# A change to a kernel

A Trainium2 kernel in raw Bass. Each change is traced through the code before it is run; then its result is given, and at the end why.

## The inputs

From the reference program:

~~~python
kernel_name = 'mk_recurrent_d2_jaxref_r8_53f242'
~~~

The reference program's inputs, by name, type and shape:

~~~text
L0_attn_x: float32 [8, 512, 128]
L0_attn_Wq: float32 [2, 128, 128]
L0_attn_Wk: float32 [128, 128]
L0_attn_Wv: float32 [128, 128]
L0_attn_Wo: float32 [128, 256]
L0_ffn_router_w: float32 [8, 128]
L0_ffn_w1_w: float32 [8, 512, 128]
L0_ffn_w1_b: float32 [8, 512]
L0_ffn_w2_w: float32 [8, 128, 512]
L0_ffn_w2_b: float32 [8, 128]
L0_ffn_wg_w: float32 [8, 512, 128]
L0_ffn_wg_b: float32 [8, 512]
L1_attn_conv_w: float32 [128, 7]
L1_attn_norm1_w: float32 [128]
L1_attn_norm2_w: float32 [128]
L1_attn_Wdecay: float32 [128, 128]
L1_attn_bdecay: float32 [128]
L1_attn_Wgate: float32 [128, 128]
L1_attn_bgate: float32 [128]
L1_attn_state_scale: float32 []
L1_attn_Wk: float32 [128, 32]
L1_attn_M: float32 [32, 32]
L1_attn_Wmem: float32 [32, 128]
L1_attn_mem_scale: float32 []
L1_attn_Wc: float32 [384, 128]
L1_attn_bc: float32 [128]
L1_attn_Wup: float32 [128, 512]
L1_attn_Wg: float32 [128, 512]
L1_attn_Wdown: float32 [512, 128]
L1_ffn_weight: float32 [128, 128]
L1_ffn_aux_weight1: float32 [128, 128]
L1_ffn_aux_weight2: float32 [128, 128]
L1_ffn_bias: float32 [128]
~~~

## The kernel

This version passes the check below. Parts that the changes do not touch are left out, as marked.

~~~python
from contextlib import ExitStack
import numpy as np
import concourse.bass as bass
from concourse import mybir
F32 = mybir.dt.float32
BF16 = mybir.dt.bfloat16
U32 = mybir.dt.uint32
I32 = mybir.dt.int32
ALU = mybir.AluOpType
ACT = mybir.ActivationFunctionType
AX = mybir.AxisListType
P = 128
NSEQ, SEQ = 8, 512
TPS = SEQ // P
NT = NSEQ * TPS
E, F = 8, 512
FC = F // P
TAPS = 7
PAD = TAPS - 1
SLOT_TILES = 2 * ((2 * NT + E - 1 + 1) // 2)
SLOTS = SLOT_TILES * P
LN_EPS, RMS_EPS = 1e-5, 1e-6
DECAY_LO, DECAY_HI = 0.05, 0.95
CUM_FLOOR = 1e-7
STEPS = [(3, 0), (0, 0), (3, 1), (0, 1), (2, 0), (1, 0), (2, 1), (1, 1)]
NS = len(STEPS)
ROUTE_AFTER = [[0], [], [], [1], [2], [3], [4], [5]]
NB = NSEQ - 2
LOCAL = 4
CONV_PARTS = LOCAL + 1, LOCAL + 2
COMBINE_AFTER = {2: 0, 3: 1, 6: 2, 7: 3}
C_ID, C_MASK, C_LOW, C_RESET, C_TILE, C_THR, C_EXP = 0, 128, 256, 384, 640, 640 + SLOT_TILES, 672 + SLOT_TILES
C_ALL = C_EXP + E
V_N1, V_N2, V_BDEC, V_BGATE, V_BC, V_BF, V_CONV, V_ALL = 0, 1, 2, 3, 4, 5, 6, 6 + TAPS
def build(nc, t, out):
    ctx = ExitStack()
    with ctx:
        def sb(name, shape, dt=F32):
            return ctx.enter_context(nc.sbuf_tensor(name, shape, dt))
        def sem(name):
            return ctx.enter_context(nc.semaphore(name))
        X = sb("X", [P, NT, P])
        XN = sb("XN", [P, NT, P])
        XNT = sb("XNT", [P, NT * P])
        SA = sb("SA", [P, NT, P])
        WGE = sb("WGE", [P, E, F])
        W1E = sb("W1E", [P, E, F])
        W2E = sb("W2E", [P, E, FC, P])
        BGE = XN[:].rearrange("p (e c) d -> p e (c d)", e=E)
        B1E = sb("B1E", [P, E, F])
        B2E = sb("B2E", [P, E, P])
        CST = sb("CST", [P, C_ALL])
        VEC = sb("VEC", [P, V_ALL])
        WQK = sb("WQK", [P, 3, P])
        ROUT = sb("ROUT", [P, E])
        VO = sb("VO", [P, 3, P])
        CVO = sb("CVO", [P, 2, P])
        YO = [sb(f"YO{u}", [P, P]) for u in range(2)]
        ROPE = sb("ROPE", [P, 4, SEQ])
        W3 = sb("W3", [P, 8, P])
        WMT = sb("WMT", [P, 32])
        MWK = sb("MWK", [32, 32 + P])
        WUP = sb("WUP", [P, F])
        WGT = sb("WGT", [P, F])
        WDN = sb("WDN", [P, FC, P])
        SCL = sb("SCL", [P, 2])
        TAPW = sb("TAPW", [P, TAPS, P])
        WST = sb("WST", [P, P])
        GF = sb("GF", [P, P])
        CHN = sb("CHN", [P, 3, P])
        HB = sb("HB", [P, 2])
        BFC = sb("BFC", [P, 3, P], BF16)
        ONB = sb("ONB", [P, P], BF16)
        HALF = sb("HALF", [P, NT])
        MEAN = sb("MEAN", [P, 1])
        MV = sb("MV", [P, NT, 2])
        VE = sb("VE", [P, NT])
        RSTD = sb("RSTD", [P, NT])
        NMR = sb("NMR", [P, NT])
        GATE = sb("GATE", [P, 2, NT])
        SLOT = sb("SLOT", [P, 2, NT], U32)
        TEXP = sb("TEXP", [P, SLOT_TILES], I32)
        ARENA = 9776
        AR = sb("AR", [P, ARENA])
        class Region:
            def __init__(self, over=AR, size=ARENA):
                self.at, self.over, self.size = 0, over, size
            def take(self, *shape):
                n = int(np.prod(shape))
                v = self.over[:, self.at:self.at + n]
                self.at += n
                assert self.at <= self.size, self.at
                if len(shape) == 2:
                    v = v.rearrange("p (a b) -> p a b", a=shape[0])
                if len(shape) == 3:
                    v = v.rearrange("p (a b c) -> p a b c", a=shape[0], b=shape[1])
                return v
        r = Region(W2E[:].rearrange("p e c d -> p (e c d)"), E * F)
        r1 = Region(W1E[:].rearrange("p e f -> p (e f)"), E * F)
        ST = r.take(NT, 6)
        LG = r.take(NT, E)
        MX = r.take(NT, 8)
        IX = r.take(NT, 8).bitcast(U32)
        IXF = r.take(NT, 2)
        SH = r.take(NT, E)
        SUME = r.take(NT)
        DIF = r.take(NT)
        OH = r.take(2, NT * E)
        MB = r.take(NT * E // 2).bitcast(BF16)
        TOT = r.take(E, NT)
        INC = r.take(E, NT)
        EXC = r.take(E, NT)
        CMP = r.take(E, NT)
        TCN = r.take(E)
        CTL = r.take(E)
        BAS = r.take(E)
        POS = r.take(NT, E)
        PIC = r.take(NT, E)
        SLF = r.take(2, NT)
        CM2 = r1.take(SLOT_TILES, E)
        TEF = r1.take(SLOT_TILES)
        ONES = r1.take(E)
        CNT = r1.take(2, NT * E)
        ZERO = r1.take(9 * P)
        rb = Region()
        XB = rb.take(2, SEQ)
        QT, U = [], []
        for u in range(2):
            if u == 1:
                kept_in_c = rb.at
            QT.append([rb.take(SEQ) for _ in range(3)])
            U.append(rb.take(TPS, 2 * P))
        RT1 = rb.take(SEQ)
        RT2 = rb.take(SEQ)
        PR = [rb.take(SEQ) for _ in range(2)]
        PT = [rb.take(SEQ) for _ in range(2)]
        O0 = [rb.take(P) for _ in range(4)]
        NM = rb.take(NS)
        DEN = rb.take(NS)
        RD = rb.take(NS)
        rc = Region()
        rc.at = kept_in_c
        XG = [rc.take(P) for _ in range(2)]
        XT = [rc.take(P) for _ in range(2)]
        ZB = [rc.take(F) for _ in range(2)]
        TB = [rc.take(F) for _ in range(2)]
        HT = [rc.take(F) for _ in range(2)]
        free = [w[:, e, :] for w in (WGE, B1E) for e in range(E)]
        def take():
            return free.pop(0)
        XNT1 = take()
        DEC = take()
        GTE = take()
        STA = take()
        MIX = take()
        SQR = take()
        H2 = take()
        G1 = take()
        OF = take()
        LOC = take()
        CLP = take()
# ... lines 162 to 168 left out
        UU = W1E[:, 0:FC, :]
        SIL = W1E[:, FC:FC + 2, :]
        HP1 = W2E[:].rearrange("p e c d -> p (e c d)")[:, 0:PAD + SEQ]
        CUM = W2E[:].rearrange("p e c d -> p (e c d)")[:, 2 * SEQ:3 * SEQ + 1]
        Y0 = XN
        Y1 = XNT[:].rearrange("p (n d) -> p n d", d=P)
        B = [ctx.enter_context(nc.psum_tensor(f"bank{i}", [P, 512], F32)) for i in range(8)]
        slots_x = nc.dram_tensor("slots_x", [SLOTS, P], F32, kind="Internal").ap()
        slots_y = nc.dram_tensor("slots_y", [SLOTS, P], F32, kind="Internal").ap()
# ... lines 178 to 244 left out
        d_y1, d_mo, d_g0, d_sg, d_x1, d_mv, d_r, d_xn, d_tr, d_xnt, d_ht = (
            sem(n) for n in ("d_y1", "d_mo", "d_g0", "d_sg", "d_x1", "d_mv", "d_r", "d_xn", "d_tr", "d_xnt", "d_ht"))
        d_dg, d_td, d_tg, d_cum, d_w, d_v, d_sta, d_comb, d_taps, d_mix, d_sq, d_ss, d_sse, d_rs, d_bc, d_h2 = (
            sem(n) for n in ("d_dg", "d_td", "d_tg", "d_cum", "d_w", "d_v", "d_sta", "d_comb", "d_taps", "d_mix",
                             "d_sq", "d_ss", "d_sse", "d_rs", "d_bc", "d_h2"))
        d_f1, d_fg, d_g, d_u, d_sil, d_uu, d_dn, d_s, d_of, d_ot, d_out, d_st = (
# ... lines 251 to 255 left out
        d_loc0 = sem("d_loc0")
        d_loc = sem("d_loc")
        d_dec = sem("d_dec")
        d_pool = sem("d_pool")
# ... lines 260 to 262 left out
        def gate_bank(b):
            return 0 if isinstance(b, int) and b == 0 else 2
# ... lines 265 to 270 left out
        def _(sp):
# ... lines 272 to 276 left out
            for name, dst, count in (("wqk", WQK, ld_attn), ("vo", VO, ld_attn), ("rope", ROPE, ld_attn),
                                     ("vec", VEC, ld_l1), ("w3", W3, ld_l1), ("wmt", WMT, ld_l1)):
                sp.dma_start(dst[:], t[name]).then_inc(count, 16)
            sp.dma_start(MWK[:, 0:32], t["m"]).then_inc(ld_l1, 16)
            sp.dma_start(MWK[:, 32:], t["wkt"]).then_inc(ld_l1, 16)
            sp.dma_start(SCL[:], t["scl"].partition_broadcast(P)).then_inc(ld_l1, 16)
            def stage(b, u):
                sp.dma_start(XB[:, u, :], XNT[:, bass.ds(b * SEQ, SEQ)]).then_inc(xb_ld[u], 16)
# ... lines 285 to 313 left out
            def store_slots(j, u):
                sp.dma_start(slots_y_t[:, bass.ds(j, 1), :], YO[u][:, None, :]).then_inc(c_st[u], 16)
# ... lines 316 to 326 left out
        def _(pool):
# ... lines 328 to 340 left out
            pool.wait_ge(ld_l1, 16 * N_L1)
            pool.tensor_scalar(WST[:], W3[:, 3, :], SCL[:, 0:1], 0.5, ALU.mult, ALU.mult).then_inc(w_ready, 1)
            pool.tensor_scalar(HB[:], VEC[:, V_BDEC:V_BGATE + 1], 0.5, None, ALU.mult).then_inc(w_ready, 1)
            pool.wait_ge(zero_out, 16 * 8)
# ... lines 345 to 360 left out
            pool.wait_ge(c_y, SLOT_TILES)
            def gather(b, lo=0, hi=TPS):
                for n in range(b * TPS + lo, b * TPS + hi):
                    for k, y in ((0, Y0), (1, Y1)):
                        pool.indirect_dma_start(
                            out=y[:, n, :], out_offset=None, in_=slots_y,
                            in_offset=bass.IndirectOffsetOnAxis(ap=SLOT[:, k, n:n + 1], axis=0)).then_inc(d_gat[b], 16)
            own = [0]
            def link(ins):
                own[0] += 1
                ins.then_inc(d_pool, 1)
                pool.wait_ge(d_pool, own[0])
            def front(b):
                tiles = slice(b * TPS, (b + 1) * TPS)
                pool.wait_ge(d_g0, b + 1)
                pool.tensor_tensor(Y0[:, tiles, :], Y0[:, tiles, :], SA[:, tiles, :], ALU.mult).then_inc(d_sg, 1)
            def scales(b):
                pool.wait_ge(d_mv, b + 1)
                link(pool.tensor_scalar(R1, MV1[:, :, 1], LN_EPS, None, ALU.add))
                link(pool.tensor_tensor(R1, R1, HALF[:, 0:TPS], ALU.pow))
                link(pool.tensor_tensor(R2, R1, R1, ALU.mult))
                link(pool.tensor_tensor(R2, R2, MV1[:, :, 1], ALU.mult))
                link(pool.tensor_scalar(R2, R2, RMS_EPS, None, ALU.add))
                link(pool.tensor_tensor(R2, R2, HALF[:, 0:TPS], ALU.pow))
                pool.tensor_tensor(RH, R1, R2, ALU.mult).then_inc(d_r, 1)
            def update(b):
                pool.wait_ge(d_w, b + 1)
                pool.tensor_tensor(GTE, GTE, CLP, ALU.mult).then_inc(d_v, 1)
            def rms(b):
                pool.wait_ge(d_sse, b + 1)
                pool.tensor_tensor(RS, SSE, HALF[:, 0:TPS], ALU.pow).then_inc(d_rs, 1)
            def gathered(b):
                pool.wait_ge(d_gat[b], 16 * 2 * TPS)
                pool.sem_inc(d_got, 1)
# ... lines 395 to 420 left out
        def _(pe):
            pe.wait_ge(ld_const, 16 * N_CONST)
            def router(b):
                pe.wait_ge(a_xnt, b + 1)
                for i in range(TPS):
                    n = b * TPS + i
                    m = n % (NT // 2)
                    mm = pe.matmul(B[6 + 2 * b // NSEQ][:, m * E:(m + 1) * E], XNT[:, n * P:(n + 1) * P], ROUT[:],
                                   start=True, stop=True)
                mm.then_inc(a_lg, 1)
            def transposes(b):
                pe.wait_ge(a_xn, b + 1)
                pe.wait_ge(a_xn2, b + 1)
                if b >= 2:
                    pe.wait_ge(a_xnt, b - 1)
                for i in range(TPS):
                    mm = pe.transpose(B[4 + b % 2][:, i * P:(i + 1) * P], XN[:, b * TPS + i, :], ident)
                mm.then_inc(a_tr, 1)
            def value_output():
                pe.wait_ge(ld_attn, 16 * N_ATTN)
                for h in range(2):
                    mm = pe.matmul(B[2][:, h * P:(h + 1) * P], VO[:, 0, :], VO[:, 1 + h, :], start=True, stop=True)
                mm.then_inc(vo_done, 1)
# ... lines 444 to 458 left out
            def xb_count(b, u):
                return (b - u) * 8 + 16
            def scores(b, u, k):
                i, h = STEPS[k]
                if k == 0:
                    pe.wait_ge(qk_done, 3 * b + 3)
                n = NS * b + k
                if not (isinstance(b, int) and n < 2):
                    pe.wait_ge(exp_done, n - 1)
                bank = B[2 + k % 2]
                pe.matmul(bank[:, 0:(i + 1) * P], QT[u][h][:, i * P:(i + 1) * P], QT[u][2][:, 0:(i + 1) * P],
                          start=True, stop=False)
                pe.matmul(bank[:, i * P:(i + 1) * P], identb, maskb, start=False, stop=True).then_inc(s_full, 1)
            def turn(b, k):
                i, h = STEPS[k]
                n = NS * b + k
                pe.wait_ge(exp_done, n + 1)
                if not (isinstance(b, int) and n < 2):
                    pe.wait_ge(pt_done, n - 1)
                for j in range(i + 1):
                    mm = pe.transpose(B[4 + k % 2][:, j * P:(j + 1) * P], PR[k % 2][:, j * P:(j + 1) * P], ident)
                mm.then_inc(t_done, 1)
# ... lines 481 to 497 left out
            def count():
                pe.wait_ge(r_m, 1)
                pe.wait_ge(one_set, 1)
                pe.wait_ge(prep, 3)
                pe.wait_ge(proj_free, 5)
                pe.matmul(B[0][:, 0:NT * E], lowb, MB, start=True, stop=True)
                pe.matmul(B[0][:, NT * E:2 * NT * E], ONB[:], MB, start=True, stop=True).then_inc(r_cnt, 1)
            def attend(b, u, first=False, last=False):
                for k in range(NS):
                    scores(b, u, k)
# ... lines 508 to 519 left out
            def finish(b):
                turn(b, NS - 1)
                weigh(b, 1, NS - 2)
                weigh(b, 1, NS - 1)
            def composite(step):
                if step == 0:
                    pe.wait_ge(ld_l1, 16 * N_L1)
                    pe.wait_ge(a_xnt, NSEQ)
                    pe.matmul(B[3][0:32, 0:P], WMT[:], W3[:, 4, :], start=True, stop=True).then_inc(w_t1, 1)
                    pe.matmul(B[4][:, 0:P], W3[:, 5, :], W3[:, 6, :], start=True, stop=True).then_inc(w_f1, 1)
                if step == 1:
                    pe.wait_ge(w_c1, 1)
                    pe.matmul(B[3][0:32, P:2 * P], MWK[:, 0:32], CHN[0:32, 0, :], start=True, stop=True
                              ).then_inc(w_t2, 1)
                    pe.wait_ge(w_d1, 1)
                    pe.matmul(B[4][:, P:2 * P], W3[:, 7, :], CHN[:, 2, :], start=True, stop=True).then_inc(w_f2, 1)
                if step == 2:
                    pe.wait_ge(w_c2, 1)
# ... lines 538 to 552 left out
                    project(0, 0, 3)
            pe.wait_ge(w_c3, 1)
            pe.wait_ge(w_gf, 1)
            pe.wait_ge(r_lg, 2)
            attend(0, 0, first=True)
            with pe.Fori(0, NB // 2 - 1) as i:
                attend(i * 2 + 1, 1)
                attend(i * 2 + 2, 0)
            attend(NB - 1, 1)
            finish(NB - 1)
            def c_turn(j, u):
                pe.wait_ge(c_ld[u], (j - u) * 8 + 16)
                if not (isinstance(j, int) and j < 1):
                    pe.wait_ge(c_xt, j)
                pe.transpose(B[0][:, 0:P], XG[u], ident).then_inc(c_tr, 1)
            def c_up(j, u, w, bank, free, full, e, wait):
                if wait:
                    pe.wait_ge(c_xt, j + 1)
                if not (isinstance(j, int) and j < 2):
                    pe.wait_ge(free, j - 1)
                pe.matmul(B[bank + u][:], XT[u], w[:, bass.ds(e, 1), :], start=True, stop=True).then_inc(full, 1)
            def c_hturn(j, u):
                pe.wait_ge(c_hid, j + 1)
                if not (isinstance(j, int) and j < 2):
                    pe.wait_ge(c_ht, j - 1)
                for c in range(FC):
                    mm = pe.transpose(B[5 + u][:, c * P:(c + 1) * P], TB[u][:, c * P:(c + 1) * P], ident)
                mm.then_inc(c_htr, 1)
            def c_down(j, u, e):
                pe.wait_ge(c_ht, j + 1)
                if not (isinstance(j, int) and j < 1):
                    pe.wait_ge(c_yo, j)
                for c in range(FC):
                    mm = pe.matmul(B[7][:, 0:P], HT[u][:, c * P:(c + 1) * P],
                                   W2E[:, bass.ds(e, 1), c, :], start=(c == 0), stop=(c == FC - 1))
                mm.then_inc(c_y, 1)
            e_next, e_this, e_last, e_old = (pe.alloc_register(f"pe_expert_{n}") for n in
                                             ("next", "this", "last", "old"))
            def c_step(j, u, last=False):
                e = pe.snap(e_this, min_val=0, max_val=E - 1)
                e_down = pe.snap(e_old, min_val=0, max_val=E - 1)
                if not last:
                    c_turn(j + 1, 1 - u)
                c_up(j, u, WGE, 1, c_z, c_g, e, True)
                if not last:
                    pe.reg_load(e_next, TEXP[0:1, bass.ds(j + 1, 1)])
                c_up(j, u, W1E, 3, c_t, c_h, e, False)
                if not (isinstance(j, int) and j < 1):
                    c_hturn(j - 1, 1 - u)
                if not (isinstance(j, int) and j < 2):
                    c_down(j - 2, u, e_down)
                pe.reg_mov(e_old, e_last)
                pe.reg_mov(e_last, e_this)
                if not last:
                    pe.reg_mov(e_this, e_next)
            pe.wait_ge(ld_moe, 16 * N_MOE)
            pe.wait_ge(exp_done, NS * NB)
            pe.wait_ge(pt_done, NS * NB)
            pe.wait_ge(o_done, TPS * NB)
            pe.wait_ge(proj_free, 4 * (NB + 1))
            pe.reg_load(e_this, TEXP[0:1, 0:1])
            pe.reg_mov(e_last, e_this)
            pe.reg_mov(e_old, e_this)
            c_turn(0, 0)
            c_step(0, 0)
            c_step(1, 1)
            c_step(2, 0)
            with pe.Fori(1, SLOT_TILES // 2 - 1) as i:
                c_step(i * 2 + 1, 1)
                c_step(i * 2 + 2, 0)
            c_step(SLOT_TILES - 1, 1, last=True)
            c_hturn(SLOT_TILES - 1, 1)
            c_down(SLOT_TILES - 2, 0, pe.snap(e_old, min_val=0, max_val=E - 1))
            c_down(SLOT_TILES - 1, 1, pe.snap(e_last, min_val=0, max_val=E - 1))
            def d_turn(b):
                pe.wait_ge(d_xn, b + 1)
                if not (isinstance(b, int) and b == 0):
                    pe.wait_ge(d_xnt, b)
                    pe.wait_ge(d_ht, b)
                if isinstance(b, int) and b == 0:
                    pe.wait_ge(proj_free, 4 * NSEQ)
                elif isinstance(b, int) and b == 1:
                    pe.wait_ge(d_tg, 1)
                for i in range(TPS):
                    pe.transpose(B[0][:, i * P:(i + 1) * P], XN1[:, i, :], ident)
                for i in range(TPS):
                    mm = pe.transpose(B[1][:, i * P:(i + 1) * P], HS1[:, i, :], ident)
                mm.then_inc(d_tr, 1)
            def d_gates(b):
                pe.wait_ge(d_ht, b + 1)
                bank = gate_bank(b)
                if bank == 0:
                    pe.wait_ge(d_xnt, 1)
                else:
                    pe.wait_ge(d_tg, b)
                    if not (isinstance(b, int) and b == 1):
                        pe.wait_ge(d_sil, FC * (b - 1))
                        pe.wait_ge(d_uu, FC * (b - 1))
                pe.matmul(B[bank][:], W3[:, 0, :], HP1[:, PAD:], start=True, stop=True)
                pe.matmul(B[bank + 1][:], W3[:, 1, :], HP1[:, PAD:], start=True, stop=True).then_inc(d_dg, 1)
            def d_conv(b, lo, hi):
                if lo == LOCAL and not (isinstance(b, int) and b == 0):
                    pe.wait_ge(d_mix, b)
                for j in range(lo, hi):
                    pe.matmul(B[4][:], TAPW[:, j, :], HP1[:, j:j + SEQ], start=(j == LOCAL), stop=False)
                if hi == TAPS:
                    pe.wait_ge(d_loc, (LOCAL - 1) * (b + 1))
                    pe.matmul(B[4][:], W3[:, 2, :], LOC, start=False, stop=False).then_inc(d_taps, 1)
            def d_state(b):
                pe.wait_ge(d_sta, b + 1)
                pe.matmul(B[4][:], WST[:], STA, start=False, stop=True).then_inc(d_comb, 1)
            def d_ffn1(b):
                pe.wait_ge(d_xnt, b + 1)
                if not (isinstance(b, int) and b == 0):
                    pe.wait_ge(d_uu, FC * b)
                pe.matmul(B[6][:], GF[:], XNT1, start=True, stop=True).then_inc(d_f1, 1)
            def d_squares(b):
                pe.wait_ge(d_sq, b + 1)
                if not (isinstance(b, int) and b == 0):
                    pe.wait_ge(d_s, b)
                for i in range(TPS):
                    mm = pe.matmul(B[7][:, i:i + 1], SQR[:, i * P:(i + 1) * P], MEAN[:], start=True, stop=True)
                mm.then_inc(d_ss, 1)
            def d_roots(b):
                pe.wait_ge(d_rs, b + 1)
                for i in range(TPS):
                    mm = pe.matmul(B[7][:, i * P:(i + 1) * P], RS[:, i:i + 1].broadcast_to([P, P]), ident,
                                   start=True, stop=True)
                mm.then_inc(d_bc, 1)
            def d_up(b, c, last=False):
                n = FC * b + c
                if c == 0:
                    pe.wait_ge(d_h2, b + 1)
                    if not (isinstance(b, int) and b == 0):
                        pe.wait_ge(d_out, b)
                elif c == 1:
                    if not last:
                        pe.wait_ge(d_tg, b + 2)
                else:
                    pe.wait_ge(d_sil, n - 1)
                pe.matmul(B[5 - 3 * (c % 2)][:], WGT[:, c * P:(c + 1) * P], H2, start=True, stop=True
                          ).then_inc(d_g, 1)
                if c == 0:
                    pe.wait_ge(d_act, b + 1)
                elif c > 1:
                    pe.wait_ge(d_uu, n - 1)
                pe.matmul(B[6 - 3 * (c % 2)][:], WUP[:, c * P:(c + 1) * P], H2, start=True, stop=True
                          ).then_inc(d_u, 1)
            def d_down(b, c):
                pe.wait_ge(d_uu, FC * b + (c + 1))
                mm = pe.matmul(B[7][:], WDN[:, c, :], UU[:, c, :], start=(c == 0), stop=(c == FC - 1))
                if c == FC - 1:
                    mm.then_inc(d_dn, 1)
            def d_back(b):
                pe.wait_ge(d_of, b + 1)
                pe.wait_ge(d_sil, FC * b + FC)
                for i in range(TPS):
                    mm = pe.transpose(B[5][:, i * P:(i + 1) * P], OF[:, i * P:(i + 1) * P], ident)
                mm.then_inc(d_ot, 1)
            def d_step(b, first=False, last=False):
                d_conv(b, CONV_PARTS[1], TAPS)
                d_state(b)
                if not last:
                    d_turn(b + 1)
                if not first:
                    d_back(b - 1)
                d_squares(b)
                if not last:
                    d_gates(b + 1)
                    d_conv(b + 1, LOCAL, CONV_PARTS[0])
                d_roots(b)
                d_ffn1(b)
                if not last:
                    d_conv(b + 1, *CONV_PARTS)
                d_up(b, 0)
                d_up(b, 1, last)
                d_down(b, 0)
                d_up(b, 2)
                d_down(b, 1)
                d_up(b, 3)
                d_down(b, 2)
                d_down(b, 3)
            pe.wait_ge(c_yo, SLOT_TILES)
            pe.wait_ge(c_ht, SLOT_TILES)
            pe.wait_ge(ld_up, 16 * N_UP)
            pe.wait_ge(w_ready, 3)
            pe.wait_ge(prep, 3)
            attend(NB, 0, first=True)
            attend(NB + 1, 1, last=True)
            finish(NB + 1)
            pe.wait_ge(exp_done, NS * NSEQ)
            pe.wait_ge(pt_done, NS * NSEQ)
            pe.wait_ge(o_done, TPS * NSEQ)
            d_conv(0, LOCAL, CONV_PARTS[1])
            d_step(0, first=True)
            with pe.Fori(1, NSEQ - 1) as b:
                d_step(b)
            d_step(NSEQ - 1, last=True)
            d_back(NSEQ - 1)
        @block.vector
        def _(dve):
            own = [0]
            def link(ins):
                own[0] += 1
                ins.then_inc(dve_own, 1)
                dve.wait_ge(dve_own, own[0])
            def stats(b):
                dve.wait_ge(ld_x[b], 16)
                for n in range(b * TPS, (b + 1) * TPS):
                    s = dve.bn_stats(ST[:, n, :], X[:, n, :])
                link(s)
                for n in range(b * TPS, (b + 1) * TPS):
                    s = dve.bn_aggr(MV[:, n, :], ST[:, n, :])
                s.then_inc(a_mv, 1)
            def normalise(b):
                dve.wait_ge(a_rstd, 2 * b + 1)
                for n in range(b * TPS, b * TPS + 2):
                    s = dve.tensor_scalar(XN[:, n, :], X[:, n, :], MV[:, n, 0:1], RSTD[:, n:n + 1], ALU.subtract,
                                          ALU.mult)
                s.then_inc(a_xn, 1)
            stats(0)
            for b in range(NSEQ):
                if b + 1 < NSEQ:
                    stats(b + 1)
                dve.wait_ge(a_mv, b + 1)
                normalise(b)
            dve.wait_ge(ld_const, 16 * N_CONST)
            dve.tensor_copy(BFC[:].rearrange("p a b -> p (a b)"), CST[:, 0:3 * P]).then_inc(prep, 1)
            def by_expert(v):
                return v.rearrange("p (n e) -> p n e", e=E)
            def top_two(half):
                dve.wait_ge(a_lg, NSEQ // 2 * (half + 1))
                tiles = slice(half * NT // 2, (half + 1) * NT // 2)
                dve.tensor_copy(LG[:, tiles, :], by_expert(B[6 + half][:, 0:NT // 2 * E])).then_inc(r_lg, 1)
                dve.wait_ge(r_lg, half + 1)
                for n in range(NT)[tiles]:
                    s = dve.max(MX[:, n, :], LG[:, n, :])
                link(s)
                for n in range(NT)[tiles]:
                    s = dve.max_index(IX[:, n, :], MX[:, n, :], LG[:, n, :])
                link(s)
            def route(part):
                if part == 0:
                    dve.tensor_tensor(SH, LG, MX[:, :, 0:1].broadcast_to([P, NT, E]), ALU.subtract)
                    dve.tensor_tensor(DIF, MX[:, :, 1], MX[:, :, 0], ALU.subtract).then_inc(r_sh, 1)
                    link(dve.tensor_copy(IXF, IX[:, :, 0:2]))
                    iexp = CST[:, None, C_EXP:C_EXP + E].broadcast_to([P, NT, E])
                    for k in range(2):
                        s = dve.tensor_tensor(by_expert(OH[:, k, :]), iexp,
                                              IXF[:, :, k:k + 1].broadcast_to([P, NT, E]), ALU.is_equal)
                    link(s)
                    dve.tensor_tensor(MB, OH[:, 0, :], OH[:, 1, :], ALU.add).then_inc(r_m, 1)
                if part == 1:
                    dve.wait_ge(r_exp, 1)
                    link(dve.tensor_reduce(SUME, SH, AX.X, ALU.add))
                    link(dve.reciprocal(GATE[:, 0, :], SUME))
                    dve.tensor_tensor(GATE[:, 1, :], DIF, GATE[:, 0, :], ALU.mult)
                if part == 2:
                    dve.wait_ge(r_cnt_out, 1)
                    link(dve.tensor_copy(TOT, CNT[:, 1, :].rearrange("p (n e) -> p e n", e=E)))
                    link(dve.tensor_tensor_scan(INC.rearrange("p e n -> p (e n)"), CST[:, C_RESET:C_RESET + NT * E],
                                                TOT.rearrange("p e n -> p (e n)"), 0.0, ALU.mult, ALU.add))
                    link(dve.tensor_tensor(EXC, INC, TOT, ALU.subtract))
                if part == 3:
                    link(dve.tensor_tensor(CMP, INC[:, :, NT - 1:NT].broadcast_to([P, E, NT]),
                                           CST[:, None, C_THR:C_THR + NT].broadcast_to([P, E, NT]), ALU.is_gt))
                    link(dve.tensor_reduce(TCN, CMP, AX.X, ALU.add))
                    dve.wait_ge(prep, 3)
                    link(dve.tensor_tensor_scan(CTL, ONES, TCN, 0.0, ALU.mult, ALU.add))
                    link(dve.tensor_tensor(BAS, CTL, TCN, ALU.subtract))
                    link(dve.tensor_scalar(BAS, BAS, float(P), None, ALU.mult))
                if part == 4:
                    link(dve.tensor_tensor(POS, by_expert(CNT[:, 0, :]), EXC.rearrange("p e n -> p n e"), ALU.add))
                    link(dve.tensor_tensor(POS, POS, BAS[:, None, :].broadcast_to([P, NT, E]), ALU.add))
                    for k in range(2):
                        link(dve.tensor_tensor(PIC, POS, by_expert(OH[:, k, :]), ALU.mult))
                        link(dve.tensor_reduce(SLF[:, k, :], PIC, AX.X, ALU.add))
# ... lines 830 to 850 left out
            def combine(b, c):
                k = {0: 2, 1: 3, 2: 6, 3: 7}[c]
                i, _ = STEPS[k]
                dve.wait_ge(pv_done, NS * b + (k + 1))
                dve.wait_ge(rd_done, NS * b + (k + 1))
                dve.wait_ge(o0_done, TPS * b + (c + 1))
                reg = B[6 + k % 2][:, 0:P]
                dve.scalar_tensor_tensor(out=SA[:, bass.ds(b * TPS + i, 1), :].rearrange("p a d -> p (a d)"), in0=reg,
                                         scalar=RD[:, k:k + 1], in1=O0[c], op0=ALU.mult, op1=ALU.add
                                         ).then_inc(o_done, 1)
            def row_max(b, k):
                i, _ = STEPS[k]
                dve.wait_ge(s_full, NS * b + (k + 1))
                dve.tensor_reduce(NM[:, k:k + 1], B[2 + k % 2][:, 0:(i + 1) * P], AX.X, ALU.max,
                                  negate=True).then_inc(max_done, 1)
            def denominator(b, k):
                dve.wait_ge(exp_done, NS * b + (k + 1))
                dve.reciprocal(RD[:, k:k + 1], DEN[:, k:k + 1]).then_inc(rd_done, 1)
            def attend(b, u, first=False, last=False):
                for k in range(NS):
                    row_max(b, k)
# ... lines 872 to 898 left out
            def finish(b):
                denominator(b, NS - 1)
                combine(b, 2)
                combine(b, 3)
# ... lines 903 to 915 left out
            def c_out(j, u, e):
                dve.wait_ge(c_y, j + 1)
                if not (isinstance(j, int) and j < 2):
                    dve.wait_ge(c_st[u], (j - u) * 8)
                dve.tensor_tensor(YO[u][:, None, :], B[7][:, None, 0:P], B2E[:, bass.ds(e, 1), :], ALU.add
                                  ).then_inc(c_yo, 1)
            e_next, e_this, e_last, e_old, e_oldest = (dve.alloc_register(f"dve_expert_{n}") for n in
                                                       ("next", "this", "last", "old", "oldest"))
            def c_step(j, u, last=False):
                first = isinstance(j, int) and j < 2
                e = dve.snap(e_this, min_val=0, max_val=E - 1)
# ... lines 927 to 968 left out
            def tiles(b):
                return bass.ds(b * TPS, TPS)
            def d_front1(b):
                dve.wait_ge(d_y1, b + 1)
                dve.wait_ge(d_got, b + 1)
                for i in range(TPS):
                    n = b * TPS + i
                    y = Y0[:, bass.ds(n, 1), :].rearrange("p a d -> p (a d)")
                    s = dve.scalar_tensor_tensor(out=y, in0=y, scalar=GATE[:, 0, bass.ds(n, 1)],
                                                 in1=Y1[:, bass.ds(n, 1), :].rearrange("p a d -> p (a d)"),
                                                 op0=ALU.mult, op1=ALU.add)
                s.then_inc(d_mo, 1)
            def d_early_gate(b):
                dve.wait_ge(d_th, b + 1)
                y = Y0[:, tiles(b), :]
                dve.scalar_tensor_tensor(out=y, in0=SIL[:, b, :].rearrange("p (i d) -> p i d", d=P), scalar=1.0, in1=y,
                                         op0=ALU.add, op1=ALU.mult).then_inc(d_g0, 1)
            def d_front2(b):
                dve.wait_ge(d_sg, b + 1)
                early = isinstance(b, int) and b < 2
                dve.scalar_tensor_tensor(out=X[:, tiles(b), :], in0=Y0[:, tiles(b), :], scalar=0.5 if early else 1.0,
                                         in1=X[:, tiles(b), :], op0=ALU.mult, op1=ALU.add).then_inc(d_x1, 1)
                dve.wait_ge(d_zero, 3)
                dve.wait_ge(d_x1, b + 1)
                for i in range(TPS):
                    s = dve.bn_stats(ST1[:, i, :], X[:, bass.ds(b * TPS + i, 1), :].rearrange("p a d -> p (a d)"))
                s.then_inc(d_own, 1)
                dve.wait_ge(d_zero, 3)
                if not (isinstance(b, int) and b == 0):
                    dve.wait_ge(d_r, b)
                dve.wait_ge(d_own, b + 1)
                for i in range(TPS):
                    s = dve.bn_aggr(MV1[:, i, :], ST1[:, i, :])
                s.then_inc(d_mv, 1)
            def d_front3(b):
                dve.wait_ge(d_mv, b + 1)
                dve.wait_ge(d_r, b + 1)
                if not (isinstance(b, int) and b == 0):
                    dve.wait_ge(d_tr, b)
                for i in range(TPS):
                    x = X[:, bass.ds(b * TPS + i, 1), :].rearrange("p a d -> p (a d)")
                    dve.tensor_scalar(XN1[:, i, :], x, MV1[:, i, 0:1], R1[:, i:i + 1], ALU.subtract, ALU.mult)
                    s = dve.tensor_scalar(HS1[:, i, :], x, MV1[:, i, 0:1], RH[:, i:i + 1], ALU.subtract, ALU.mult)
                s.then_inc(d_xn, 1)
            def d_decay(b):
                dve.wait_ge(d_td, b + 1)
                dve.tensor_scalar(DEC, DEC, 2 * DECAY_LO - 1, 2 * DECAY_HI - 1, ALU.max, ALU.min).then_inc(d_dec, 1)
                dve.wait_ge(d_dec, 2 * b + 1)
                dve.tensor_scalar(DEC, DEC, 0.5, 0.5, ALU.mult, ALU.add).then_inc(d_dec, 1)
            def d_cumulate(b):
                dve.wait_ge(d_dec, 2 * b + 2)
                dve.tensor_tensor_scan(CUM[:, 1:], DEC, ZERO1, 1.0, ALU.mult, ALU.add).then_inc(d_cum, 1)
            def d_update(b):
                dve.wait_ge(d_tg, b + 1)
                dve.scalar_tensor_tensor(out=GTE, in0=GTE, scalar=1.0, in1=HP1[:, PAD:], op0=ALU.add, op1=ALU.mult)
                dve.wait_ge(d_cum, b + 1)
                dve.tensor_scalar(CLP, CUM[:, 0:SEQ], 1.0 / CUM_FLOOR, 1.0, ALU.mult, ALU.min).then_inc(d_w, 1)
            def d_scan(b):
                dve.wait_ge(d_v, b + 1)
                if not (isinstance(b, int) and b == 0):
                    dve.wait_ge(d_comb, b)
                dve.tensor_tensor_scan(STA, GTE, DEC, 0.0, ALU.add, ALU.mult).then_inc(d_sta, 1)
            def d_mixed(b):
                dve.wait_ge(d_comb, b + 1)
                dve.scalar_tensor_tensor(out=MIX, in0=B[4][:], scalar=VEC[:, V_BC:V_BC + 1], in1=XNT1, op0=ALU.add,
                                         op1=ALU.add).then_inc(d_mix, 1)
            def d_meansq(b):
                dve.wait_ge(d_ss, b + 1)
                if not (isinstance(b, int) and b == 0):
                    dve.wait_ge(d_rs, b)
                dve.tensor_scalar(SSE, B[7][:, 0:TPS], RMS_EPS, None, ALU.add).then_inc(d_sse, 1)
            def d_local(b, j):
                dve.wait_ge(d_loc0, b + 1)
                if not (isinstance(b, int) and b == 0 and j == 1):
                    dve.wait_ge(d_loc, (LOCAL - 1) * b + (j - 1))
                dve.scalar_tensor_tensor(out=LOC, in0=HP1[:, j:j + SEQ], scalar=VEC[:, V_CONV + j:V_CONV + j + 1],
                                         in1=LOC, op0=ALU.mult, op1=ALU.add).then_inc(d_loc, 1)
            def d_h2_of(b):
                dve.wait_ge(d_bc, b + 1)
                dve.wait_ge(d_mix, b + 1)
                dve.scalar_tensor_tensor(out=H2, in0=B[7][:], scalar=VEC[:, V_N2:V_N2 + 1], in1=MIX, op0=ALU.mult,
                                         op1=ALU.mult).then_inc(d_h2, 1)
            def d_gated(b, c):
                n = FC * b + c
                dve.wait_ge(d_u, n + 1)
                dve.wait_ge(d_sil, n + 1)
                dve.tensor_tensor(UU[:, c, :], B[6 - 3 * (c % 2)][:], SIL[:, c % 2, :], ALU.mult).then_inc(d_uu, 1)
            def d_sum(b):
                dve.wait_ge(d_dn, b + 1)
                if not (isinstance(b, int) and b == 0):
                    dve.wait_ge(d_ot, b)
                dve.tensor_tensor(OF, B[7][:], MIX, ALU.add).then_inc(d_s, 1)
                dve.wait_ge(d_s, b + 1)
                dve.wait_ge(d_fg, b + 1)
                dve.tensor_tensor(OF, OF, G1, ALU.mult).then_inc(d_of, 1)
            def d_add(b):
                dve.wait_ge(d_ot, b + 1)
                dve.tensor_tensor(X[:, tiles(b), :], X[:, tiles(b), :], B[5][:].rearrange("p (i d) -> p i d", d=P),
                                  ALU.add).then_inc(d_out, 1)
            def d_step(b, first=False, front=True, last=False):
                d_mixed(b)
                if not first:
                    d_add(b - 1)
                d_meansq(b)
                if not last:
                    d_local(b + 1, 1)
                    d_local(b + 1, 2)
                    d_decay(b + 1)
                d_h2_of(b)
                if front:
                    d_front1(b + 2)
                if not last:
                    d_cumulate(b + 1)
                    d_update(b + 1)
                d_gated(b, 0)
                d_gated(b, 1)
                if front:
                    d_front2(b + 2)
                if not last:
                    d_local(b + 1, 3)
                    d_scan(b + 1)
                d_gated(b, 2)
                d_gated(b, 3)
                if front:
                    d_front3(b + 2)
                d_sum(b)
            dve.wait_ge(c_hid, SLOT_TILES)
            dve.wait_ge(c_htr, SLOT_TILES)
            dve.wait_ge(c_y, SLOT_TILES)
            attend(NB, 0, first=True)
            attend(NB + 1, 1, last=True)
            finish(NB + 1)
            d_decay(0)
            d_cumulate(0)
            d_update(0)
            for j in range(1, LOCAL):
                d_local(0, j)
            d_scan(0)
            d_front3(1)
            d_step(0, first=True)
            with dve.Fori(1, NSEQ - 2) as b:
                d_step(b)
            d_step(NSEQ - 2, front=False)
            d_step(NSEQ - 1, front=False, last=True)
            d_add(NSEQ - 1)
        @block.scalar
        def _(act):
            act.wait_ge(one_set, 1)
            act.activation(MEAN[:], ONB[:, 0:1], ACT.Copy, scale=1.0 / P).then_inc(prep, 1)
            def normalise(b):
                act.wait_ge(ld_x[b], 16)
                act.wait_ge(a_rstd, 2 * b + 2)
                for n in range(b * TPS + 2, (b + 1) * TPS):
                    s = act.activation(XN[:, n, :], X[:, n, :], ACT.Identity, bias=NMR[:, n:n + 1],
                                       scale=RSTD[:, n:n + 1])
                s.then_inc(a_xn2, 1)
            def transposed(b):
                act.wait_ge(a_tr, b + 1)
                act.activation(XNT[:, b * SEQ:(b + 1) * SEQ], B[4 + b % 2][:], ACT.Copy).then_inc(a_xnt, 1)
            for b in range(NSEQ):
                normalise(b)
                if b >= 1:
                    transposed(b - 1)
            transposed(NSEQ - 1)
            act.wait_ge(ld_l1, 16 * N_L1)
            act.wait_ge(w_t1, 1)
            act.activation(CHN[0:32, 0, :], B[3][0:32, 0:P], ACT.Copy).then_inc(w_c1, 1)
            act.wait_ge(w_f1, 1)
            act.activation(CHN[:, 2, :], B[4][:, 0:P], ACT.Copy).then_inc(w_d1, 1)
            act.wait_ge(w_t2, 1)
            act.activation(CHN[0:32, 1, :], B[3][0:32, P:2 * P], ACT.Copy).then_inc(w_c2, 1)
            act.wait_ge(w_f2, 1)
            act.activation(GF[:], B[4][:, P:2 * P], ACT.Copy).then_inc(w_gf, 1)
            act.wait_ge(w_t3, 1)
            act.activation(CHN[:, 0, :], B[3][:, 2 * P:3 * P], ACT.Copy, scale=SCL[:, 1:2]).then_inc(w_c3, 1)
            def exponent(b, k):
                i, _ = STEPS[k]
                n = NS * b + k
                act.wait_ge(max_done, n + 1)
                if not (isinstance(b, int) and n < 2):
                    act.wait_ge(t_done, n - 1)
                act.activation(PR[k % 2][:, 0:(i + 1) * P], B[2 + k % 2][:, 0:(i + 1) * P], ACT.Exp,
                               bias=NM[:, k:k + 1], accum_out=DEN[:, k:k + 1]).then_inc(exp_done, 1)
            def turned(b, k):
                i, _ = STEPS[k]
                n = NS * b + k
                act.wait_ge(t_done, n + 1)
                if not (isinstance(b, int) and n < 2):
                    act.wait_ge(pv_done, n - 1)
                act.activation(PT[k % 2][:, 0:(i + 1) * P], B[4 + k % 2][:, 0:(i + 1) * P], ACT.Copy
                               ).then_inc(pt_done, 1)
            def head0(b, c):
                k = {0: 0, 1: 1, 2: 4, 3: 5}[c]
                n = NS * b + k
                act.wait_ge(pv_done, n + 1)
                act.wait_ge(rd_done, n + 1)
                reg = B[6 + k % 2][:, 0:P]
                act.activation(O0[c], reg, ACT.Copy, scale=RD[:, k:k + 1]).then_inc(o0_done, 1)
            def values(b, u):
                act.wait_ge(proj_full, 4 * b + 4)
                act.activation(U[u][:, 0:2, :], B[0][:].rearrange("p (i d) -> p i d", i=2), ACT.Copy)
                act.activation(U[u][:, 2:4, :], B[1][:].rearrange("p (i d) -> p i d", i=2), ACT.Copy
                               ).then_inc(proj_free, 1)
            def attend(b, u, first=False, last=False):
                for k in range(NS):
                    if k in (3, 4):
                        head0(b, k - 3)
                    if k == 7:
                        head0(b, 2)
                    if k == 0 and not first:
                        head0(b - 1, 3)
                    exponent(b, k)
                    if not (first and k == 0):
                        turned(b if k else b - 1, (k - 1) % NS)
                    if isinstance(b, int) and b == 0:
                        if k == 1:
                            act.wait_ge(r_sh, 1)
                            act.activation(SH, SH, ACT.Exp)
                            act.activation(DIF, DIF, ACT.Exp).then_inc(r_exp, 1)
                        if k == 2:
                            act.wait_ge(r_cnt, 1)
                            act.activation(CNT.rearrange("p a b -> p (a b)"), B[0][:], ACT.Copy).then_inc(r_cnt_out, 1)
                    if isinstance(b, int) and b == NB:
                        if k == 5:
                            d_front1(0)
# ... lines 1194 to 1207 left out
            def finish(b):
                turned(b, NS - 1)
                if b == NSEQ - 1:
                    d_gates(0)
                head0(b, 3)
            values(0, 0)
            for j in range(TAPS):
                s = act.activation(TAPW[:, j, :], W3[:, 2, :], ACT.Copy, scale=VEC[:, V_CONV + j:V_CONV + j + 1])
            s.then_inc(w_am, 1)
            attend(0, 0, first=True)
# ... lines 1218 to 1222 left out
            def c_xturned(j, u):
                act.wait_ge(c_tr, j + 1)
                if not (isinstance(j, int) and j < 2):
                    act.wait_ge(c_h, j - 1)
                act.activation(XT[u], B[0][:, 0:P], ACT.Copy).then_inc(c_xt, 1)
            def c_hturned(j, u):
                act.wait_ge(c_htr, j + 1)
                if not (isinstance(j, int) and j < 2):
                    act.wait_ge(c_y, j - 1)
                act.activation(HT[u], B[5 + u][:], ACT.Copy).then_inc(c_ht, 1)
            def c_gelu_of(j, u):
                act.wait_ge(c_z, j + 1)
                act.activation(ZB[u], ZB[u], ACT.Gelu).then_inc(c_gelu, 1)
            def load_slots(j, u):
                act.dma_start(XG[u][:, None, :], slots_x_t[:, bass.ds(j, 1), :]).then_inc(c_ld[u], 16)
            def c_step(j, u, first=False, last=False, load=True):
                if not last:
                    c_xturned(j + 1, 1 - u)
                    if load:
                        load_slots(j + 3, 1 - u)
                c_gelu_of(j, u)
                if not first:
                    c_hturned(j - 1, 1 - u)
# ... lines 1246 to 1255 left out
            with act.Fori(1, SLOT_TILES // 2 - 2) as i:
                c_step(i * 2 + 1, 1)
                c_step(i * 2 + 2, 0)
            c_step(SLOT_TILES - 3, 1, load=False)
            c_step(SLOT_TILES - 2, 0, load=False)
            c_step(SLOT_TILES - 1, 1, last=True)
            c_hturned(SLOT_TILES - 1, 1)
            def d_front1(b):
                act.wait_ge(d_got, b + 1)
                for i in range(TPS):
                    n = b * TPS + i
                    y = Y1[:, bass.ds(n, 1), :].rearrange("p a d -> p (a d)")
                    s = act.activation(y, y, ACT.Copy, scale=GATE[:, 1, bass.ds(n, 1)])
                s.then_inc(d_y1, 1)
            def d_front2(b):
                act.wait_ge(d_mo, b + 1)
                y = Y0[:, bass.ds(b * TPS, TPS), :]
                act.activation(y, y, ACT.Silu).then_inc(d_g0, 1)
            def d_tanh(b):
                act.wait_ge(d_mo, b + 1)
                act.activation(SIL[:, b, :], Y0[:, b * TPS:(b + 1) * TPS, :].rearrange("p i d -> p (i d)"), ACT.Tanh,
                               scale=0.5).then_inc(d_th, 1)
            def d_turned(b):
                act.wait_ge(d_tr, b + 1)
                if not (isinstance(b, int) and b == 0):
                    act.wait_ge(d_taps, b)
                    act.wait_ge(d_dg, b)
                    act.wait_ge(d_w, b)
                act.activation(HP1[:, PAD:], B[1][:], ACT.Copy, scale=VEC[:, V_N1:V_N1 + 1]).then_inc(d_ht, 1)
            def d_local0(b):
                act.wait_ge(d_ht, b + 1)
                if not (isinstance(b, int) and b == 0):
                    act.wait_ge(d_taps, b)
                act.activation(LOC, HP1[:, 0:SEQ], ACT.Copy, scale=VEC[:, V_CONV:V_CONV + 1]).then_inc(d_loc0, 1)
            def d_xturned(b):
                act.wait_ge(d_tr, b + 1)
                if not (isinstance(b, int) and b == 0):
                    act.wait_ge(d_f1, b)
                    act.wait_ge(d_mix, b)
                act.activation(XNT1, B[0][:], ACT.Copy).then_inc(d_xnt, 1)
            def d_gates(b):
                act.wait_ge(d_dg, b + 1)
                if not (isinstance(b, int) and b == 0):
                    act.wait_ge(d_sta, b)
                bank = gate_bank(b)
                act.activation(DEC, B[bank][:], ACT.Tanh, bias=HB[:, 0:1], scale=0.5).then_inc(d_td, 1)
                act.activation(GTE, B[bank + 1][:], ACT.Tanh, bias=HB[:, 1:2], scale=0.5).then_inc(d_tg, 1)
            def d_square(b):
                act.wait_ge(d_mix, b + 1)
                if not (isinstance(b, int) and b == 0):
                    act.wait_ge(d_ss, b)
                act.activation(SQR, MIX, ACT.Square).then_inc(d_sq, 1)
            def d_gate1(b):
                act.wait_ge(d_f1, b + 1)
                if not (isinstance(b, int) and b == 0):
                    act.wait_ge(d_of, b)
                act.activation(G1, B[6][:], ACT.Tanh, bias=VEC[:, V_BF:V_BF + 1]).then_inc(d_act, 1)
            def d_gate1_silu(b):
                act.wait_ge(d_act, b + 1)
                act.activation(G1, G1, ACT.Silu).then_inc(d_fg, 1)
            def d_silu(b, c):
                n = FC * b + c
                act.wait_ge(d_g, n + 1)
                if not (isinstance(n, int) and n < 2):
                    act.wait_ge(d_uu, n - 1)
                act.activation(SIL[:, c % 2, :], B[5 - 3 * (c % 2)][:], ACT.Silu).then_inc(d_sil, 1)
            def d_step(b, front=True, last=False):
                d_square(b)
                if not last:
                    d_turned(b + 1)
                if not last:
                    d_local0(b + 1)
                    d_gates(b + 1)
                if front:
                    d_front1(b + 2)
                d_gate1(b)
                if not last:
                    d_xturned(b + 1)
                d_silu(b, 0)
                if front:
                    d_front2(b + 2)
                d_silu(b, 1)
                d_gate1_silu(b)
                d_silu(b, 2)
                d_silu(b, 3)
# ... lines 1341 to 1349 left out
            with act.Fori(1, NSEQ - 2) as b:
                d_step(b)
            d_step(NSEQ - 2, front=False)
            d_step(NSEQ - 1, front=False, last=True)
_PAIRS_APART = np.concatenate([np.arange(0, P, 2), np.arange(1, P, 2)])
def _rope_tables():
    theta = (np.float32(10000.0) ** (np.float32(-2.0) * np.arange(0, P, 2, dtype=np.float32) / np.float32(P)))
    ang = np.arange(SEQ, dtype=np.float32)[None, :] * np.tile(theta.astype(np.float32), 2)[:, None]
    sign = np.where(np.arange(P) < P // 2, 1.0, -1.0).astype(np.float32)[:, None]
    cos, sin = np.cos(ang), np.sin(ang) * sign
    scale = np.float32(P ** -0.5)
    return np.ascontiguousarray(np.stack([cos, sin, cos * scale, sin * scale], axis=1).astype(np.float32))
def _constants():
    c = np.zeros((P, C_ALL), np.float32)
    r = np.arange(P)
    c[:, C_ID:C_ID + P] = np.eye(P)
    c[:, C_MASK:C_MASK + P] = np.where(r[None, :] > r[:, None], -1e30, 0.0)
    c[:, C_LOW:C_LOW + P] = r[:, None] < r[None, :]
    c[:, C_RESET:C_RESET + NT * E] = np.arange(NT * E) % NT != 0
    c[:, C_TILE:C_TILE + SLOT_TILES] = np.arange(SLOT_TILES)
    c[:, C_THR:C_THR + NT] = P * np.arange(NT)
    c[:, C_EXP:C_EXP + E] = np.arange(E)
    return c
def kernel(**inputs):
# ... lines 1374 to 1376 left out
    def cont(x):
        return np.ascontiguousarray(x)
# ... lines 1379 to 1407 left out
    }
    nc = bacc.Bacc("TRN2", target_bir_lowering=False, num_devices=1)
    t = {k: nc.dram_tensor(f"in_{k}", v.shape, mybir.dt.from_np(v.dtype), kind="ExternalInput").ap()
         for k, v in arrays.items()}
    out = nc.dram_tensor("out", (NSEQ * SEQ, P), F32, kind="ExternalOutput").ap()
# ... lines 1413 to 1416 left out
~~~

## The check

Each version is built for the chip and then run in the instruction-level simulator with its race detector on. The run must end, and the outputs must be finite and agree with the reference within bounds. A version can fail by a data race, a semaphore race, a deadlock, NaN or inf, wrong values, a read of memory that it has not written, or a refusal by the build. The simulator fills memory that was never written with NaN and refuses most reads of bytes that still belong to an earlier tile.

## Change 1, to the kernel above

~~~diff
--- before.py
+++ after.py
@@ -26,7 +26,7 @@
 NS = len(STEPS)
 ROUTE_AFTER = [[0], [], [], [1], [2], [3], [4], [5]]
 NB = NSEQ - 2
-LOCAL = 4
+LOCAL = 5
 CONV_PARTS = LOCAL + 1, LOCAL + 2
 COMBINE_AFTER = {2: 0, 3: 1, 6: 2, 7: 3}
 C_ID, C_MASK, C_LOW, C_RESET, C_TILE, C_THR, C_EXP = 0, 128, 256, 384, 640, 640 + SLOT_TILES, 672 + SLOT_TILES
@@ -655,9 +655,10 @@
                     pe.wait_ge(d_mix, b)
                 for j in range(lo, hi):
                     pe.matmul(B[4][:], TAPW[:, j, :], HP1[:, j:j + SEQ], start=(j == LOCAL), stop=False)
-                if hi == TAPS:
-                    pe.wait_ge(d_loc, (LOCAL - 1) * (b + 1))
-                    pe.matmul(B[4][:], W3[:, 2, :], LOC, start=False, stop=False).then_inc(d_taps, 1)
+            def d_conv_end(b):
+                d_conv(b, CONV_PARTS[1], TAPS)
+                pe.wait_ge(d_loc, (LOCAL - 1) * (b + 1))
+                pe.matmul(B[4][:], W3[:, 2, :], LOC, start=False, stop=False).then_inc(d_taps, 1)
             def d_state(b):
                 pe.wait_ge(d_sta, b + 1)
                 pe.matmul(B[4][:], WST[:], STA, start=False, stop=True).then_inc(d_comb, 1)
@@ -710,18 +711,18 @@
                     mm = pe.transpose(B[5][:, i * P:(i + 1) * P], OF[:, i * P:(i + 1) * P], ident)
                 mm.then_inc(d_ot, 1)
             def d_step(b, first=False, last=False):
-                d_conv(b, CONV_PARTS[1], TAPS)
+                d_conv_end(b)
                 d_state(b)
                 if not last:
                     d_turn(b + 1)
                 if not first:
                     d_back(b - 1)
+                d_ffn1(b)
                 d_squares(b)
                 if not last:
                     d_gates(b + 1)
                     d_conv(b + 1, LOCAL, CONV_PARTS[0])
                 d_roots(b)
-                d_ffn1(b)
                 if not last:
                     d_conv(b + 1, *CONV_PARTS)
                 d_up(b, 0)
@@ -1085,7 +1086,8 @@
                 if front:
                     d_front2(b + 2)
                 if not last:
-                    d_local(b + 1, 3)
+                    for j in range(3, LOCAL):
+                        d_local(b + 1, j)
                     d_scan(b + 1)
                 d_gated(b, 2)
                 d_gated(b, 3)
~~~

### Trace

1. The hunks in order:
   - `LOCAL` goes from 4 to 5, so `CONV_PARTS` goes from (5, 6) to (6, 7). This touches LOC, TAPW, HP1, B[4] and `d_loc`.
   - The `hi == TAPS` tail leaves `d_conv` for a new `d_conv_end(b)` (LOC matmul, B[4], `d_taps`).
   - PE `d_step` calls `d_conv_end(b)`, and `d_ffn1(b)` moves from after `d_roots(b)` to before `d_squares(b)` (B[6], XNT1, `d_f1`, waits on `d_xnt`, `d_uu`).
   - Vector `d_step` loops `for j in range(3, LOCAL)`, so j = 3, 4.

2. Is every tap counted once? LOC starts as tap 0 in `d_local0` and gains j = 1..4. For b=0, `d_conv(0, LOCAL, CONV_PARTS[1])` is range(5, 7): j=5 with start=True, then j=6. For b+1, `d_conv(b + 1, LOCAL, CONV_PARTS[0])` gives j=5 and `d_conv(b + 1, *CONV_PARTS)` gives j=6. `d_conv_end` calls `d_conv(b, 7, 7)`: an empty loop, and lo=7 skips the `d_mix` wait. Seven taps, each once.

3. Would the old tail have fired twice? `d_conv(b+1, 6, 7)` and the opening call now have hi=7, but the tail is out of `d_conv`. `d_taps` therefore rises once per b, from `d_conv_end`: 1 at b=0, 4 at b=3, 8 at b=7. That matches `act.wait_ge(d_taps, b)`.

4. B[4] accumulation: the start=True matmul is j=5, first in both paths. Later ones use start=False: j=6, LOC, then WST with STA. A `first_mm` clears only its own bank and quadrants, by the Trainium skill's PSUM page, and the matmuls between go to other banks. The start for b+1 waits `d_mix` ≥ b+1, after the vector read of B[4]. For b=0, B[4]'s attention reads end with `pt_done` at NS*NSEQ.

5. `d_loc` counts: each b adds 4. At b=0, j=1 skips the wait, then j=2,3,4 wait 1,2,3; PE waits 4. At b=3 the waits are 12,13,14,15 and PE waits 16. At b=7 they are 28..31 and PE waits 32. Vector makes them in order: `range(1, LOCAL)` up front for b=0, and j=1,2 then 3,4 of b+1 within step b. The skill's VectorE page says a same-engine read after write needs a semaphore; the new j=4 read and write of LOC waits for j=3's increment.

6. Operands of the new tap: HP1[:, 4:516] lies inside PAD+SEQ = 518 columns. VEC column V_CONV+4 = 10 is below V_ALL = 13, and all seven TAPW entries are still filled. `d_loc0` ≥ b+1 implies HP1 was written through scalar's `d_ht` wait.

7. Could HP1 or LOC be overwritten under j=4? `d_turned(b)` and `d_local0(b)` wait `d_taps` ≥ b. That increment follows PE's wait for `d_loc` = 4b, so all four reads of the earlier sequence are complete.

8. Can the early `d_ffn1(b)` block? It waits `d_xnt` ≥ b+1 and `d_uu` ≥ 4b. For b<7, `d_turn(b+1)` just before has already waited `d_xnt` ≥ b+1. For b=7, `d_xturned(7)` is in scalar's step 6, needing `d_tr` ≥ 8, `d_f1` ≥ 7 and `d_mix` ≥ 7, all from PE work of step 6 and vector's `d_mixed(6)`. `d_uu` ≥ 4b was already demanded by `d_down(b-1, 3)`. No cycle appears.

9. B[6] under the earlier write: gated reads of b-1 end with `d_uu` ≥ 4b, and `d_gate1(b-1)` ended before `d_up(b-1, 0)` through `d_act`. For b=0, attention's B[6] reads end with `o_done` at 32, since each combine waits its `o0_done`. Next, `d_up(b, 0)` writes B[6] after `d_act` ≥ b+1. Each pair is ordered.

10. Did some consumer rely on `d_f1` meaning that roots were issued? `d_gate1(b)` touches B[6] and G1, with `d_of` ≥ b before overwriting G1. `d_xturned(b+1)` overwrites XNT1, whose readers are `d_ffn1(b)` and `d_mixed(b)`; it waits `d_f1` and `d_mix`, both ≥ b+1, and `d_tr` for B[0]. `d_h2_of` and `d_silu` use `d_bc` and `d_g`. Nothing printed leaned on the old position.

11. Vector's j=4 before `d_scan(b+1)`: its `d_loc0` ≥ b+2 was already met by j=1 in the same step, so it adds delay but no new dependency. Scalar's `d_xturned(0)` call and PE's first `d_gates(0)` are in left-out lines and unchanged by the diff.

12. Weighing: no fault was found. The riskiest access is the early matmul into B[6] by `d_ffn1(b)`, closed by `pe.wait_ge(d_uu, FC * b)` and, at b=0, by `pe.wait_ge(o_done, TPS * NSEQ)`. Tap totals agree, apart from a small rounding-order shift. The forecast is a pass.

Verdict before the run: it passes the check (chance of passing: 93 in 100).

### Result

The version passed the check.

## Why change 1 passed

A near version deadlocked:

~~~text
DeadlockException: Deadlock detected!
simulate(): machine quiescent with 53 timeline(s) still parked — deadlock:
  core 0 I-2139: parked on SemWait { wait: SyncWait { sync_type: semaphore, id: 231, ant_name: Some("d_loc"), wait_mode: sem_ge_imm, wait_value: Some(8), wait_reg: None }, receive_overhead_ns: 29 }
  core 0 I-3566: parked on SemWait { wait: SyncWait { sync_type: semaphore, id: 218, ant_name: Some("d_u"), wait_mode: sem_ge_imm, wait_value: Some(1), wait_reg: None }, receive_overhead_ns: 11 }
[cut]
~~~

From that version to this one:

~~~diff
--- before.py
+++ after.py
@@ -656,7 +656,8 @@
                 for j in range(lo, hi):
                     pe.matmul(B[4][:], TAPW[:, j, :], HP1[:, j:j + SEQ], start=(j == LOCAL), stop=False)
-                if hi == TAPS:
-                    pe.wait_ge(d_loc, (LOCAL - 1) * (b + 1))
-                    pe.matmul(B[4][:], W3[:, 2, :], LOC, start=False, stop=False).then_inc(d_taps, 1)
+            def d_conv_end(b):
+                d_conv(b, CONV_PARTS[1], TAPS)
+                pe.wait_ge(d_loc, (LOCAL - 1) * (b + 1))
+                pe.matmul(B[4][:], W3[:, 2, :], LOC, start=False, stop=False).then_inc(d_taps, 1)
             def d_state(b):
                 pe.wait_ge(d_sta, b + 1)
@@ -711,5 +712,5 @@
                 mm.then_inc(d_ot, 1)
             def d_step(b, first=False, last=False):
-                d_conv(b, CONV_PARTS[1], TAPS)
+                d_conv_end(b)
                 d_state(b)
                 if not last:
~~~

The fragile place is the PE's wait on `d_loc`. With `LOCAL = 5`, `CONV_PARTS` is (6, 7), so `d_conv(b + 1, *CONV_PARTS)`, issued before `d_up(b, 0)`, has hi equal to `TAPS`.

In the near version the tail `if hi == TAPS:` therefore ran inside that call. At b=0 it waits for (LOCAL - 1) * 2 = 8, which is the message's `d_loc` value. The vector engine supplies only 4 plus j=1 and j=2 of sequence 1, so 6. Its j=3 and j=4 stand behind `d_gated(0, 0)`, which waits `d_u` ≥ 1, the second parked wait. That increment comes from `d_up(0, 0)`, behind the PE's wait. The cycle follows from the code, and both values match the message.

Here the wait stands only in `d_conv_end(b)`, called first in `d_step(b)`. By then `d_up(b - 1, ...)` is issued, the gated products can finish, and j=3, 4 can bring `d_loc` to 4(b+1). The same split also keeps the LOC matmul and the `d_taps` increment at one per sequence. By the code, the near version would issue them again in the opening `d_conv(0, LOCAL, CONV_PARTS[1])`. What that alone would do was not run.

On a chip. No chip run of this version is shown, and a pass in the simulator leaves that open.

The trace in hindsight. The forecast was right. Steps 3 and 5 decided it: the tail fires once per sequence, and vector supplies 4 increments each, 4 to 32. There is a gap, however: step 3 asked only whether the tail fires twice, and step 8 sought cycles only around `d_ffn1(b)`. Neither set the `d_loc` wait against `d_gated(b, 0)` and `d_up(b, 0)`, the cycle of the near version. Step 11 came nearest with j=4 before `d_scan(b+1)`, but weighed only `d_loc0`. Step 11 rests partly on left-out lines for sequence 0 and says so. The pass settles, for the simulator, the doubts over B[6] and XNT1 under the earlier `d_ffn1`.

To carry over. When a constant that splits a loop changes and a wait hangs on an end test such as `hi == TAPS`, list every call that now meets the test. For each, check that the increments awaited do not stand behind work that this queue issues later.
